# Epilogue rework: ELU, residual sum and layer norm, with the residual added by PE identity matmuls in PSUM

A Trainium2 kernel in raw Bass, reviewed for correctness before it was run.

## The reference

~~~python
import numpy as np
import jax
import jax.numpy as jnp
def _softmax(x, axis=-1):
    return jax.nn.softmax(x, axis=axis)
def _gelu(x):
    return jax.nn.gelu(x, approximate=True)
def _silu(x):
    return jax.nn.silu(x)
def _sigmoid(x):
    return jax.nn.sigmoid(x)
def _layernorm(x, axis=-1, eps=1e-05):
    m = jnp.mean(x, axis=axis, keepdims=True)
    v = jnp.var(x, axis=axis, keepdims=True)
    return (x - m) / jnp.sqrt(v + eps)
def _scatter_add(tgt, idx, src, axis=0):
    return tgt.at[idx].add(src)
def _segment_sum(src, seg, n):
    return jax.ops.segment_sum(src, seg, n)
kernel_name = 'mk_gnn_resnorm_d1_gnn_r8_8cd8c2'
def setup_inputs(seed: int=0):
    np.random.seed(seed)
    _w = jnp.asarray
    def _rec_inputs():
        import jax
        import jax.numpy as jnp
        _gk = jax.random.key(seed)
        x = -0.000202 + 1 * jax.random.normal(jax.random.fold_in(_gk, 1), (6250, 128), jnp.float32)
        _s = jax.random.randint(jax.random.fold_in(_gk, 2), (100000,), 0, 6250, jnp.int32)
        _d = jax.random.randint(jax.random.fold_in(_gk, 3), (100000,), 0, 6250, jnp.int32)
        _loop = jnp.arange(6250, dtype=jnp.int32)
        src = jnp.concatenate([_s, _d, _loop])
        dst = jnp.concatenate([_d, _s, _loop])
        _o = jnp.argsort(dst, stable=True)
        src = src[_o]
        dst = dst[_o]
        edge_attr_128 = -6.47781e-05 + 0.999943 * jax.random.normal(jax.random.fold_in(_gk, 11), (206250, 128), jnp.float32)
        return (x, src, dst, edge_attr_128)
    x, src, dst, edge_attr_128 = _rec_inputs()
    def _L0_gnn_setup():
        import jax, jax.numpy as jnp
        import numpy as np
        N_NODES = 6250
        N_EDGES = 200000
        F = 128
        UNITS = 128
        def leaky_relu2(x):
            return jnp.where(x > 0, x, 0.2 * x)
        def glorot(key, shape):
            lim = np.sqrt(6.0 / (shape[0] + shape[1]))
            return jax.random.uniform(key, shape, jnp.float32, -lim, lim)
        key = jax.random.key(seed)
        ks = jax.random.split(key, 8)
        node = jax.random.normal(ks[0], (N_NODES, F), jnp.float32)
        edge = jax.random.normal(ks[1], (N_EDGES, F), jnp.float32)
        edge_index = jax.random.randint(ks[2], (N_EDGES, 2), 0, N_NODES, jnp.int64)
        W_lin = glorot(ks[3], (F, UNITS))
        b_lin = jnp.zeros((UNITS,), jnp.float32)
        W_att = glorot(ks[4], (2 * F, UNITS))
        b_att = jnp.zeros((UNITS,), jnp.float32)
        w_alpha = glorot(ks[5], (UNITS, 1))
        return {'node': node, 'edge': edge, 'edge_index': edge_index, 'W_lin': W_lin, 'b_lin': b_lin, 'W_att': W_att, 'b_att': b_att, 'w_alpha': w_alpha}
    _L0_gnn_all = _L0_gnn_setup()
    _L0_gnn_in = {k: v for k, v in _L0_gnn_all.items() if k in ('W_lin', 'b_lin', 'W_att', 'b_att', 'w_alpha')}
    del _L0_gnn_all
    return {'x': x, 'src': src, 'dst': dst, 'edge_attr_128': edge_attr_128, 'L0_gnn_W_lin': _L0_gnn_in['W_lin'], 'L0_gnn_b_lin': _L0_gnn_in['b_lin'], 'L0_gnn_W_att': _L0_gnn_in['W_att'], 'L0_gnn_b_att': _L0_gnn_in['b_att'], 'L0_gnn_w_alpha': _L0_gnn_in['w_alpha']}
def reference(x, src, dst, edge_attr_128, L0_gnn_W_lin, L0_gnn_b_lin, L0_gnn_W_att, L0_gnn_b_att, L0_gnn_w_alpha):
    import jax
    import jax.numpy as jnp
    def _L0_gnn_ref(node, edge, edge_index, W_lin, b_lin, W_att, b_att, w_alpha):
        import jax, jax.numpy as jnp
        import numpy as np
        N_NODES = 6250
        N_EDGES = 200000
        F = 128
        UNITS = 128
        def leaky_relu2(x):
            return jnp.where(x > 0, x, 0.2 * x)
        def glorot(key, shape):
            lim = np.sqrt(6.0 / (shape[0] + shape[1]))
            return jax.random.uniform(key, shape, jnp.float32, -lim, lim)
        recv = edge_index[:, 0]
        send = edge_index[:, 1]
        n_in = node[recv]
        n_out = node[send]
        wn_out = n_out @ W_lin + b_lin
        e_ij = leaky_relu2(jnp.concatenate([n_in, n_out], axis=-1) @ W_att + b_att)
        a_ij = (e_ij @ w_alpha)[:, 0]
        seg_max = jax.ops.segment_max(a_ij, recv, num_segments=N_NODES)
        seg_max = jnp.where(jnp.isfinite(seg_max), seg_max, 0.0)
        a_exp = jnp.exp(a_ij - seg_max[recv])
        denom = jax.ops.segment_sum(a_exp, recv, num_segments=N_NODES)
        alpha = a_exp / jnp.maximum(denom[recv], 1e-12)
        n_i = jax.ops.segment_sum(alpha[:, None] * wn_out, recv, num_segments=N_NODES)
        return jax.nn.elu(n_i)
    edge_index_t = jnp.stack([src, dst], axis=1)
    x = _layernorm(x + _L0_gnn_ref(x, edge_attr_128, edge_index_t, L0_gnn_W_lin, L0_gnn_b_lin, L0_gnn_W_att, L0_gnn_b_att, L0_gnn_w_alpha), axis=-1)
    return x
_drawn_inputs = setup_inputs
def setup_inputs(seed=0):
    import zlib
    import numpy as np
    out = dict(_drawn_inputs(seed))
    spreads = {'L0_gnn_b_lin': (0.0, 0.1), 'L0_gnn_b_att': (0.0, 0.8)}
    factors = {}
    for name, (base, spread) in spreads.items():
        noise = np.random.default_rng([zlib.crc32(name.encode()), seed]).standard_normal(out[name].shape)
        drawn = base * np.exp(spread * noise) if base else spread * noise
        out[name] = jnp.asarray(drawn.astype(out[name].dtype))
    for name, factor in factors.items():
        out[name] = (out[name] * factor).astype(out[name].dtype)
    return out
~~~

## The kernel before

This version passed the check below.

Parts that the change does not touch are left out, as marked.

~~~python
from contextlib import ExitStack
import concourse.bass as bass
from concourse import mybir
F32 = mybir.dt.float32
BF16 = mybir.dt.bfloat16
I32 = mybir.dt.int32
ALU = mybir.AluOpType
ACT = mybir.ActivationFunctionType
AX_X = mybir.AxisListType.X
P = 128
BIG = float(2.0 ** 100)
LOW = float(2.0 ** 90)
EPS = 1e-5
SLOPE = 0.2
def gnn_kernel(nc, x, src, dst, w_lin, b_lin, w_att, b_att, w_alpha, out):
    N, F = x.shape
    E = src.shape[0]
    NB = -(-N // P)
    TAIL = N - (NB - 1) * P
    C = 4
    CHUNK = C * P
    PER = 4
    UNIT = P
    U = 8
    R = 2 * F
    PLACE = R + 1
    W = 512
    PIECE = W // 2
    LOCAL = W.bit_length() - 1
    PHASES = LOCAL + P.bit_length() - 1
    UNIT_BITS = UNIT.bit_length() - 1
    PAD_PLACES = NB * (UNIT - 1)
    PROWS = -(-PAD_PLACES // W)
    PC = PROWS * W // P
    PAD_ROW = NB * P
    SENDER_BITS = 13
    BLOCK_BITS = SENDER_BITS + UNIT_BITS
    MARK = 1 << 30
    OPEN = 3
    SETS = OPEN + 1
    WINDOWS = W * P // UNIT
    HALVES = 2
    LEFT = HALVES * (NB - 1)
    KEPT = WINDOWS - LEFT
    NO = KEPT // PER
    LEFT_ROWS = LEFT * UNIT // W
    FULL_ROWS = P - LEFT_ROWS
    FROM = [0] + [W * P + n * FULL_ROWS * W for n in range(OPEN)]
    E_L = E - FROM[OPEN]
    ROWS_L, REST_L = E_L // W, E_L % W
    LEFT_AT = [None] + [FULL_ROWS] * (OPEN - 1) + [ROWS_L + 1]
    PADS_FROM = LEFT_AT[OPEN] + LEFT_ROWS
    NL = -(-((E_L + LEFT * UNIT + PAD_PLACES) // UNIT) // PER)
    NCHS = [NO] * OPEN + [NL]
    BEGIN = [NO * s for s in range(SETS)]
    NCH = sum(NCHS)
    EACH_LEFT = LEFT * UNIT // P
# ... lines 58 to 77 left out
    PAD_AT = ends_in[0]
    SORTED = [(starts_in[runs_of(s) - 1] + stages_of(s, runs_of(s) - 1)) % 2 for s in range(SETS)]
    PREPARING = 3
    COUNTING = 11
    PADDING = 10
    GAP = 1
    LANE_RING = 4
    ROWS_EACH = 8
    ROW_CHUNKS = -(-UNIT // ROWS_EACH)
    RING_S = 2
    COUNTS_S = 4
# ... lines 89 to 97 left out
    SORT_FROM, SORTED_AT = [None, 1], [None]
# ... lines 99 to 114 left out
    blocks_at = {at + 1: s for at, s in senders_at.items()}
    EMPTY_AT = SORTED_AT[OPEN - 1] + 3
    PADS_AT = SORT_FROM[OPEN] + PREPARING + COUNTING + LOCAL * (LOCAL - 1) // 4 + PADDING - 1
    TOTALS_AT = SORT_FROM[OPEN] + PREPARING + COUNTING + 1
    RAW_AT, LAST_AT, COUNT_AT = 12, 20, 23
    entry_at = {BEGIN[s] + 2: s for s in range(OPEN)}
    absent_at = {BEGIN[s] + 4: s for s in range(OPEN)}
    carry_at = {BEGIN[s] + 6: s for s in range(OPEN)}
    GROUPS = PER
    GROUP = KEPT // GROUPS
    boundary_at = {BEGIN[s + 1] - 3: s for s in range(OPEN)}
    group_at = {BEGIN[s] + NO // GROUPS * (g + 1) + 1: (s, g) for s in range(OPEN) for g in range(GROUPS - 1)}
    X_LESS_AT = 100
    single_no = {k: n for n, k in enumerate(range(ROW_CHUNKS - 1, NCH, ROW_CHUNKS))}
    single_of = {n: k for k, n in single_no.items()}
    units_by_pool = {k: [c for c in range(C) if c < C - 1 or k not in single_no] for k in range(NCH)}
    come = [0] * NCH
    for k in range(NCH):
        come[k] = (come[k - U] if k >= U else 0) + 16 * len(units_by_pool[k])
    assert all(at + U + 2 < BEGIN[s] for at, s in senders_at.items())
    assert all(at < BEGIN[s + 1] - 4 for at, s in group_at.items() for s in [s[0]])
    aside_no = {}
    for name in (("rows", 0), ("order", 0), ("cols", 0)):
        aside_no[name] = len(aside_no) + 1
    for k in range(NCH):
# ... lines 140 to 147 left out
    QUADS = -(-NB // 4)
    PAIRS = -(-NB // 2)
    TABLE_BEFORE = [0, 1, 2, 3, 4, 5, 6, 7, 8]
    TABLE_BEHIND = {1: [9, 10], 3: [11, 12], 5: [13, 14], 6: [15], 7: [16, 17], 8: [18, 19], 9: [20, 21], 10: [22, 23]}
    TABLE_LAST = [24]
    table = nc.dram_tensor("qv_table", [(NB + 1) * P, R], F32, kind="Internal").ap()
    flat_table = table.rearrange("n r -> (n r)")
    pads_dram = nc.dram_tensor("pads", [P, PC], F32, kind="Internal").ap()
    sorted_dram = [nc.dram_tensor(f"windows{s}", [WINDOWS, UNIT], F32, kind="Internal").ap() for s in range(OPEN)]
    lanes_dram = [nc.dram_tensor(f"lane_list{s}", [P * W], BF16, kind="Internal").ap() for s in range(SETS)]
    with ExitStack() as ctx:
        def sb(name, shape, dt):
            return ctx.enter_context(nc.sbuf_tensor(name, shape, dt))
        def psum(name, shape, dt):
            return ctx.enter_context(nc.psum_tensor(name, shape, dt))
        def sem(name):
            return ctx.enter_context(nc.semaphore(name))
# ... lines 165 to 261 left out
        stats = spare[:, 0:6 * NB].rearrange("p (b s) -> p b s", s=6)
        moments = spare[:, 6 * NB:8 * NB].rearrange("p (b s) -> p b s", s=2)
        early = rows[:].rearrange("p u c r -> p (u c r)")
        qv_out = early[:, 0:4 * R].rearrange("p (s n r) -> p s n r", s=2, r=R)
        xT = early[:, 4 * R:4 * R + 8 * P].rearrange("p (s c) -> p s c", s=2)
        elu_work = early[:, 0:NB * F].rearrange("p (b f) -> p b f", f=F)
        turned_ps = psum("turned_ps", [P, 4 * CHUNK], F32)
        aside = turned_ps[:, 0:CHUNK]
        weights_ps = turned_ps[:, CHUNK:2 * CHUNK]
        unit_sums_ps = turned_ps[:, 2 * CHUNK:4 * CHUNK].rearrange("p (i c) -> p i c", i=PER)[:, :, 0:F + 1]
        hidden_ps = psum("hidden_ps", [P, 2, CHUNK], F32)
        masked_ps = psum("masked_ps", [P, 2, CHUNK], F32)
        pair_ps = [hidden_ps[:], turned_ps[:, 2 * CHUNK:4 * CHUNK].rearrange("p (n c) -> p n c", n=2)]
        chosen = leaky[:].rearrange("p r e -> p (r e)").bitcast(BF16).rearrange("p (c n) -> p c n", c=PER)
        sender_ints = sloped[:, 0, :].bitcast(I32)
        sender_parts = sloped[:, 1, :].bitcast(BF16).rearrange("p (h n) -> p h n", h=2)
        rows_i = rows_of[:].bitcast(I32)
        kept_i = kept[:].bitcast(I32)
        onehotT_b = onehotT[:].bitcast(BF16).rearrange("p r (e h) -> p r e h", h=2)[:, :, :, 1]
        columns_i = columns[:].bitcast(I32)
        senders_of = senders[:].rearrange("q s (c n) -> q s n c", n=P)
        fresh_at = fresh[:].rearrange("p (u t) -> p u t", t=2)
        new_peaks_at = peaks[:, 2:].rearrange("p (u t) -> p u t", t=2)
        lows_at = lows[:].rearrange("p (u t) -> p u t", t=2)
        filled = sem("filled")
# ... lines 287 to 352 left out
        leaky_ready = sem("leaky_ready")
        masked_done = sem("masked_done")
        unit_low_ready = sem("unit_low_ready")
        new_low_ready = sem("new_low_ready")
        growth_ready = sem("growth_ready")
        weightsT_ready = sem("weightsT_ready")
        weights_done = sem("weights_done")
        weights_ready = sem("weights_ready")
        shrink_ready = sem("shrink_ready")
        low_sums_done = sem("low_sums_done")
        high_sums_done = sem("high_sums_done")
        sums_ready = sem("sums_ready")
        x_less = sem("x_less")
        finish = sem("finish")
        sqrt_done = sem("sqrt_done")
        divided = sem("divided")
        exp_done = sem("exp_done")
        mixed = sem("mixed")
        measured = sem("measured")
        spread = sem("spread")
        normed_a = sem("normed_a")
        normed_v = sem("normed_v")
        stored = sem("stored")
        SLICES = 7
        BY = NB // SLICES
        LEAD = 2
        FILLS = 9
        X_STEP = 4
        assert SLICES * BY == NB
        BATCHES = [(0, 3), (3, 5), (5, 6), (6, 7)]
        LAST_V = 4
        assert BATCHES[-1][1] * BY == NB
        def blocks_of(engine, k, times=1):
            word = nc.values_load_multi_w_load_instructions(
                packed[:, k:k + 1],
                engines=(engine,), min_val=0, max_val=(1 << 30) - 1,
                skip_runtime_bounds_check_because="they are four numbers of blocks of eight bits, each below 64")[1][0]
            turn = times.bit_length() - 1
            return [nc.s_assert_within((word & 63) * times if turn > 8 * n else word >> 8 * n - turn & 63 * times,
                                       0, (NB - 1) * times,
                                       skip_runtime_bounds_check_because="they are numbers of blocks, below NB")
                    for n in range(PER)]
        def rows_at_unit(k, c):
            if c == C - 1 and k in single_no:
                return single_rows[:, single_no[k] % RING_S, :]
            return rows[:, k % U, c, :]
        def fetched_in(n):
            return fetched[n % COUNTS_S], (n // COUNTS_S + 1) * UNIT * 16
        def place(k):
            s = min(k // NO, OPEN)
            return s, k - BEGIN[s]
        block = ctx.enter_context(nc.Block())
        @block.sync
        def _(sp):
            def load_edges(s):
                whole = FULL_ROWS if 0 < s < OPEN else P if s == 0 else ROWS_L
                for side, a in enumerate((src, dst)):
                    sp.dma_start(keys_i[0:whole, side, :],
                                 a[FROM[s]:FROM[s] + whole * W].rearrange("(p c) -> p c", c=W)).then_inc(edges_in[s], 16)
                    if s == OPEN:
                        sp.dma_start(keys_i[ROWS_L:ROWS_L + 1, side, 0:REST_L],
                                     a[E - REST_L:E].rearrange("(p c) -> p c", p=1)).then_inc(edges_in[s], 16)
            load_edges(0)
            sp.wait_ge(filled, 2)
            sp.dma_start(x_sb[:, 0:NB - 1, :],
                         x[0:(NB - 1) * P, :].rearrange("(b p) f -> p b f", p=P)).then_inc(x_in, 16)
            sp.dma_start(x_sb[0:TAIL, NB - 1, :], x[(NB - 1) * P:N, :]).then_inc(x_in, 16)
            for g in range(PAIRS):
                n = min(2, NB - 2 * g)
# ... lines 422 to 426 left out
            def read_kept(s):
                sp.wait_ge(scattered, 64 * (s + 1))
                sp.dma_start(kept[0:NO, :], sorted_dram[s][0:KEPT, :].rearrange("(n c) e -> n (c e)", c=PER)).then_inc(kept_in[s], 16)
                sp.dma_start(firsts[0:GROUP, 0, :].bitcast(F32),
                             sorted_dram[s][0:KEPT, 0:1].rearrange("(g m) e -> m (g e)", m=GROUP), allow_slow_non_contiguous=True).then_inc(firsts_in[s], 16)
                following = sorted_dram[s][1:KEPT + 1, 0:1].rearrange("(g m) e -> m (g e)", m=GROUP)
                sp.dma_start(firsts[0:GROUP - 1, 1, :].bitcast(F32), following[0:GROUP - 1, :],
                             allow_slow_non_contiguous=True).then_inc(firsts_in[s], 16)
                sp.dma_start(firsts[GROUP - 1:GROUP, 1, 0:GROUPS - 1].bitcast(F32),
                             following[GROUP - 1:GROUP, 0:GROUPS - 1], allow_slow_non_contiguous=True).then_inc(firsts_in[s], 16)
            def store_lanes(s):
                sp.wait_ge(lanes_ready, s + 1)
# ... lines 439 to 584 left out
        def _(act):
# ... lines 586 to 635 left out
            def rows_out(s):
# ... lines 637 to 639 left out
                else:
                    act.wait_ge(turned, 2 * (runs_of(0) - 1) + 1)
                    a.activation(rows_of[:], weights_ps, ACT.Copy).then_inc(aside_out, 1)
            def columns_out(s):
                aside_copy(("cols", s), columns[:].rearrange("p (c n) -> p c n", n=P)[:, :, 0:NO],
# ... lines 645 to 648 left out
            def stage_p(k):
                s, n = place(k)
                if n == 0:
                    act.wait_ge(blk_packed, 4 * (s + 1))
                of = blocks_of(mybir.EngineType.Activation, k, F)
                if k >= 2:
                    act.wait_ge(hidden_done, k - 1)
                for c in range(C):
                    last = a.activation(p_unit[:, k % 2, c * F:(c + 1) * F], p_all[:, bass.ds(of[c], F)], ACT.Copy)
                last.then_inc(p_staged, 1)
            def slope(k):
                act.wait_ge(hidden_done, k + 1)
                if k >= 2:
                    act.wait_ge(leaky_ready, k - 1)
                a.activation(sloped[:, k % 2, :], hidden_ps[:, k % 2, :], ACT.Copy, scale=SLOPE).then_inc(sloped_ready, 1)
            def weigh(k):
                if k >= 2:
                    act.wait_ge(weights_done, k - 1)
                act.wait_ge(new_low_ready, k + 1)
                at = place(k)[1] * 2 * PER + 2
                for n in range(PER):
                    unit = slice(n * UNIT, (n + 1) * UNIT)
                    last = a.activation(weightsT[:, k % 2, unit], masked_ps[:, k % 2, unit], ACT.Exp,
                                        bias=peaks[:, at + 2 * n:at + 2 * n + 1])
                last.then_inc(weightsT_ready, 1)
            def lessen(k):
                act.wait_ge(growth_ready, k + 1)
                if k >= 4:
                    act.wait_ge(sums_ready, (k - 3) * PER)
                a.activation(shrink[:, k % 4, :], growth[:, k % 4, :], ACT.Exp, scale=-1.0).then_inc(shrink_ready, 1)
            def copy_weights(k):
                act.wait_ge(weights_done, k + 1)
                if k >= 2:
                    act.wait_ge(high_sums_done, k - 1)
                a.activation(weights[:, k % 2, :], weights_ps, ACT.Copy).then_inc(weights_ready, 1)
            act.wait_ge(p_ready, PAIRS)
            for k in range(2):
                stage_p(k)
# ... lines 687 to 706 left out
            def besides(k):
                if k in turn_at:
                    s, run = turn_at[k]
                    act.wait_ge(aside_ps, aside_no["turn", (s, run)])
                    piece_out(s, run, aside, keys[:, 1 - ends_in[run], :]).then_inc(aside_out, 1)
                if k in rows_at:
# ... lines 713 to 720 left out
                    group_out(*group_at[k])
                if k in boundary_at:
                    s = boundary_at[k]
                    group_out(s, GROUPS - 1)
                    aside_copy(("lows", s), lows_T[:], aside[0:NB, 0:P])
                    aside_copy(("old", s), lows_at[:, 0:NCHS[s + 1] * PER, 0], aside[:, 0:NCHS[s + 1] * PER])
                if COUNT_AT <= k < COUNT_AT + NB:
                    b = k - COUNT_AT
                    act.wait_ge(signed, b + 1)
                    act.wait_ge(raw_ready, 3)
                    a.activation(counting[:], last_blocks[:], ACT.Sign, bias=thresholds[:, b + 1:b + 2],
                                 accum_out=signs[:, b + 1:b + 2]).then_inc(signed, 1)
                b = (k - X_LESS_AT) * X_STEP
                if 0 <= b < NB:
                    at = slice(b, min(b + X_STEP, NB))
                    a.activation(x_sb[:, at, :], x_sb[:, at, :], ACT.Copy, bias=-1.0).then_inc(x_less, 1)
            def group_out(s, g):
                aside_copy(("group", (s, g)), peaks_T[0:GROUP, g, :], aside[0:GROUP, 0:P])
            for k in range(NCH):
                step(k)
            for g in range(SLICES):
                at = slice(g * BY, (g + 1) * BY)
                act.wait_ge(divided, g + 1)
                a.activation(elu_work[:, at, :], sums[:, at, 0:F], ACT.Exp).then_inc(exp_done, 1)
            for n, (first, end) in enumerate(BATCHES):
                at = slice(first * BY, end * BY)
                act.wait_ge(spread, 3 * n + 1)
                a.activation(recip[:, at], recip[:, at], ACT.Sqrt).then_inc(sqrt_done, 1)
                act.wait_ge(spread, 3 * n + 3)
                for b in range(first * BY, min(end * BY, NB - LAST_V)):
                    a.activation(x_sb[:, b, :], x_sb[:, b, :], ACT.Identity, scale=recip[:, b:b + 1],
                                 bias=offset[:, b:b + 1]).then_inc(normed_a, 1)
        @block.tensor
        def _(pe):
            t = nc.tensor
            pe.wait_ge(consts, 6)
            pe.wait_ge(filled, FILLS)
            pe.wait_ge(weights_in, 11 * 16)
            pe.wait_ge(bias_split, 7)
            pe.wait_ge(x_in, 32)
            def turn_x(q):
                if q >= 2:
                    pe.wait_ge(xT_ready, q - 1)
                for n in range(min(4, NB - 4 * q)):
                    mm = t.transpose(masked_ps[:, q % 2, n * P:(n + 1) * P], x_sb[:, 4 * q + n, :], identf[:])
                mm.then_inc(xT_ps, 1)
            def project(g):
                pe.wait_ge(xT_ready, g // 2 + 1)
# ... lines 769 to 771 left out
                for n in range(min(2, NB - 2 * g)):
# ... lines 773 to 775 left out
                    mm = t.matmul(whole, onesb[:], bias_parts[:], start=False, stop=True, skip_group_check=True)
                mm.then_inc(pqv_ps, 1)
            def table_pair(g):
                if g % 2 == 0 and g // 2 + 1 < QUADS:
# ... lines 780 to 786 left out
            for run in range(runs_of(0) - 1):
                for h in (0, 1):
# ... lines 789 to 791 left out
                    for at in range(0, PIECE, P):
                        mm = t.transpose(turned_ps[:, h * CHUNK + at:h * CHUNK + at + P],
                                         keys[:, ends_in[run], h * PIECE + at:h * PIECE + at + P], identf[:])
                    mm.then_inc(turned, 1)
                for g in TABLE_BEHIND.get(run, []):
                    table_pair(g)
            def aside_free(name):
                pe.wait_ge(aside_out, aside_no[name] - 1)
            def turn_rows(s):
# ... lines 801 to 804 left out
                for c in range(C):
                    mm = t.transpose(aside[:, c * P:(c + 1) * P], keys[:, SORTED[s], c * P:(c + 1) * P], identf[:])
                mm.then_inc(aside_ps, 1)
                if s == 0:
                    for c in range(C):
                        mm = t.transpose(weights_ps[:, c * P:(c + 1) * P], keys[:, SORTED[s], c * P:(c + 1) * P], identf[:])
                    mm.then_inc(turned, 1)
            def spread_ranks(s):
                pe.wait_ge(windowed, 7 * s + 7)
                aside_free(("order", s))
                t.matmul(aside, onesf[:], ranks[:], start=True, stop=True).then_inc(aside_ps, 1)
            def turn_kept(s):
                pe.wait_ge(kept_in[s], 16)
                aside_free(("cols", s))
                for c in range(C):
                    mm = t.transpose(aside[:, c * P:c * P + NO], kept[0:NO, c * P:(c + 1) * P], identf[0:NO, 0:NO])
                mm.then_inc(aside_ps, 1)
            def choose_senders():
                pe.wait_ge(aside_out, aside_no["rows", 0])
                pe.wait_ge(parts_made, 5)
                for c in range(PER):
                    pe.wait_ge(chosen_ready, c + 1)
                    for h in (0, 1):
                        mm = t.matmul(weights_ps[:, 0:KEPT], sender_parts[:, h, c * UNIT:(c + 1) * UNIT], chosen[:, c, 0:KEPT],
                                      start=(c == 0 and h == 0), stop=(c == PER - 1 and h == 1))
                mm.then_inc(chosen_ps, 1)
            turn_rows(0)
            spread_ranks(0)
# ... lines 833 to 852 left out
            def mask(k):
# ... lines 854 to 857 left out
                t.matmul(whole, other[:], onehotT_b[:, k % 4, :], start=True, stop=False)
                t.matmul(whole, w_cols[:], leaky[:, k % 2, :], start=False, stop=True).then_inc(masked_done, 1)
            def turn_weights(k):
                pe.wait_ge(weightsT_ready, k + 1)
                if k >= 1:
                    pe.wait_ge(weights_ready, k)
                for c in range(C):
                    mm = t.transpose(weights_ps[:, c * P:(c + 1) * P], weightsT[:, k % 2, c * P:(c + 1) * P], identf[:])
                mm.then_inc(weights_done, 1)
            def unit_sums(k, first, end, done):
                pe.wait_ge(weights_ready, k + 1)
                if k >= 1:
                    pe.wait_ge(sums_ready, (k - 1) * PER + end)
                for c in range(first, end):
                    mm = t.matmul(unit_sums_ps[:, c, :], weights[:, k % 2, c * P:(c + 1) * P],
                                  rows_at_unit(k, c)[:, F:PLACE], start=True, stop=True)
                mm.then_inc(done, 1)
            def low_sums(k):
                unit_sums(k, 0, PER // 2, low_sums_done)
# ... lines 877 to 900 left out
            def besides(k):
                if k in turn_at:
# ... lines 903 to 907 left out
                    for c in range(C):
                        mm = t.transpose(aside[:, c * P:(c + 1) * P], keys[:, ends_in[run], c * P:(c + 1) * P], identf[:])
                    mm.then_inc(aside_ps, 1)
                if k in rows_at:
                    turn_rows(rows_at[k])
# ... lines 913 to 916 left out
                if k == TOTALS_AT:
                    pe.wait_ge(counted, 2 + 2 * 10 + 1)
                    aside_free(("totals", OPEN))
                    t.matmul(aside[:, 0:NB + 1], onesf[:], all_signs[:], start=True, stop=True).then_inc(aside_ps, 1)
                if k in absent_at:
                    s = absent_at[k]
                    pe.wait_ge(lasts_ready, s + 1)
                    aside_free(("absent", s))
                    for g in range(GROUPS):
                        mm = t.matmul(aside[0:NB, 0:1], last_of[0:GROUP, g, :], onesf[0:GROUP, 0:1],
                                      start=(g == 0), stop=(g == GROUPS - 1))
                    mm.then_inc(aside_ps, 1)
                if k in group_at:
                    turn_peaks(*group_at[k])
                if k in boundary_at:
# ... lines 932 to 935 left out
                    for g in range(GROUPS):
                        t.matmul(aside[0:NB, 0:P], last_of[0:GROUP, g, :], peaks_T[0:GROUP, g, :], start=(g == 0), stop=False)
                    t.matmul(aside[0:NB, 0:P], carry[:], lows_T[:], start=False, stop=True).then_inc(aside_ps, 1)
                    pe.wait_ge(unit_block_ready, s + 1)
                    aside_free(("old", s))
                    units = NCHS[s + 1] * PER
                    t.matmul(aside[:, 0:units], lows_T[:], unit_block[:, 0:units], start=True, stop=True).then_inc(aside_ps, 1)
            def turn_peaks(s, g):
                pe.wait_ge(new_low_ready, BEGIN[s] + NO // GROUPS * (g + 1))
                aside_free(("group", (s, g)))
                t.transpose(aside[0:GROUP, 0:P], new_peaks_at[:, g * GROUP:(g + 1) * GROUP, 0], identf[:]).then_inc(aside_ps, 1)
            for k in range(NCH):
                step(k)
        @block.vector
        def _(dve):
            v = nc.vector
            v.memset(bias_f[:], 0.0).then_inc(filled, 1)
            v.memset(x_sb[:, NB - 1, :], 0.0).then_inc(filled, 1)
            v.memset(identf[:], 0.0).then_inc(filled, 1)
            v.memset(other[:], -BIG).then_inc(filled, 1)
            v.memset(onesf[:], 1.0).then_inc(filled, 1)
            v.memset(onesb[:], 1.0).then_inc(filled, 1)
            v.memset(pad_rows[:], 0.0).then_inc(filled, 1)
            v.memset(single_rows[:, :, R:PLACE], 1.0).then_inc(filled, 1)
            v.memset(peaks[:, 0:1], 0.5 * BIG).then_inc(filled, 1)
            dve.wait_ge(consts, 4)
            v.tensor_copy(part_f[:], part_i[:]).then_inc(consts_v, 1)
            v.tensor_copy(window_no[:], window_i[:]).then_inc(consts_v, 1)
            v.tensor_scalar(thresholds[:], block_i[:], -1.0, 0.5, ALU.mult, ALU.add).then_inc(consts_v, 1)
            v.tensor_scalar(bit_i[:], part_i[:], 1, None, ALU.bitwise_and).then_inc(consts_v, 1)
            v.tensor_copy(block_f[:], block_i[:]).then_inc(consts_v, 1)
            v.memset(signs[:, 0:1], float(W)).then_inc(signed, 1)
            dve.wait_ge(consts_v, 4)
            v.tensor_scalar(row_sign[:], bit_i[:], -2.0, 1.0, ALU.mult, ALU.add).then_inc(consts_v, 1)
            v.tensor_scalar(pad_row_bit[:], pad_i[:], LOCAL, 1, ALU.arith_shift_right, ALU.bitwise_and).then_inc(pad_steps, 1)
            v.tensor_scalar(pad_col[:], pad_i[:], W - 1, None, ALU.bitwise_and).then_inc(pad_steps, 1)
            dve.wait_ge(pad_steps, 2)
            v.tensor_scalar(pad_up[:], pad_col[:], -2.0, float(W - 1), ALU.mult, ALU.add).then_inc(pad_steps, 1)
            v.tensor_scalar(pad_turn[:], pad_row_bit[:], -1.0, 1.0, ALU.mult, ALU.add).then_inc(pad_steps, 1)
            v.tensor_scalar(pad_sign[:], pad_row_bit[:], 2.0, -1.0, ALU.mult, ALU.add).then_inc(pad_steps, 1)
            dve.wait_ge(pad_steps, 5)
            v.tensor_tensor(pad_up[:], pad_up[:], pad_turn[:], ALU.mult).then_inc(pad_steps, 1)
            dve.wait_ge(pad_steps, 6)
            v.tensor_tensor(pad_up[:], pad_up[:], pad_i[:], ALU.add).then_inc(pad_steps, 1)
            dve.wait_ge(pad_steps, 7)
            v.tensor_copy(pad_col[:], pad_up[:]).then_inc(pad_steps, 1)
# ... lines 982 to 988 left out
            def pack_keys(s, packing):
                first, second = keys_i[packing, 0, :], keys_i[packing, 1, :]
                v.tensor_scalar(first, first, SENDER_BITS, MARK, ALU.logical_shift_left, ALU.bitwise_or).then_inc(prepared[s], 1)
                dve.wait_ge(prepared[s], 1)
                v.tensor_tensor(first, first, second, ALU.bitwise_or).then_inc(prepared[s], 1)
            def sign_rows(s):
                dve.wait_ge(prepared[s], 2)
                v.tensor_scalar(keys[:, 0, :], keys[:, 0, :], row_sign[:], None, ALU.mult).then_inc(prepared[s], 1)
            def make_pad_rows():
                dve.wait_ge(weights_in, 11 * 16)
                dve.wait_ge(filled, FILLS)
                v.tensor_scalar(pad_rows[:, 0:F], w_row[:], 0.0, -2.0 * LOW, ALU.is_gt, ALU.mult).then_inc(pad_rows_ready, 1)
                dve.wait_ge(pad_rows_ready, 1)
                v.tensor_scalar(pad_rows[:, 0:F], pad_rows[:, 0:F], LOW, None, ALU.add).then_inc(pad_rows_ready, 2)
                v.tensor_scalar(w_cols[:], onesf[:], w_col[:], None, ALU.mult).then_inc(w_cols_ready, 1)
            def compare(src, dst, dist):
                ins, outs = [x.rearrange("p (m t d) -> p m t d", t=2, d=dist) for x in (src, dst)]
# ... lines 1006 to 1013 left out
            def find_windows(s):
                n = 7 * s
                dve.wait_ge(aside_ps if s == 0 else aside_out, aside_no["rows", s])
                windows = (aside if s == 0 else rows_of[:]).rearrange("p (c e) -> p c e", c=PER)
                v.tensor_reduce(limits[:, 0, :], windows, AX_X, ALU.max).then_inc(windowed, 1)
                v.tensor_reduce(limits[:, 1, :], windows, AX_X, ALU.min).then_inc(windowed, 1)
                dve.wait_ge(windowed, n + 2)
                v.tensor_scalar(limit_blocks[:], limits[:].bitcast(I32), BLOCK_BITS, 63, ALU.arith_shift_right,
# ... lines 1022 to 1025 left out
                v.scalar_tensor_tensor(out=rank_block[:], in0=mixed_up[:], scalar=64.0, in1=limit_blocks[:, 0, :],
                                       op0=ALU.mult, op1=ALU.max).then_inc(windowed, 1)
                dve.wait_ge(windowed, n + 5)
                v.scalar_tensor_tensor(out=rank[:], in0=rank_block[:], scalar=float(WINDOWS), in1=window_no[:],
                                       op0=ALU.mult, op1=ALU.add).then_inc(windowed, 1)
                dve.wait_ge(windowed, n + 6)
                v.tensor_tensor(ranks[:].rearrange("p (c n) -> p c n", c=PER), identf[:].unsqueeze(1).to_broadcast([P, PER, P]),
                                rank[:].unsqueeze(2).to_broadcast([P, PER, P]), ALU.mult).then_inc(windowed, 1)
            def find_places(s, half):
                dve.wait_ge(aside_ps, aside_no["order", s])
                if half:
                    dve.wait_ge(ranked, 3 * s + 2)
                for c in (0, 1) if half == 0 else (2, 3):
                    last = v.tensor_scalar(lower[:, c % 2, :], aside, rank[:, c:c + 1], None, ALU.is_lt, ALU.add,
                                           accum_out=place_f[:, c:c + 1])
                    last.then_inc(aside_out if c == PER - 1 else ranked, 1)
                if half:
                    dve.wait_ge(ranked, 3 * (s + 1))
# ... lines 1044 to 1367 left out
            def new_peaks(k):
# ... lines 1369 to 1378 left out
                v.tensor_tensor_scan(peaks[:, at + 1:at + 1 + 2 * PER], fresh[:, k * (2 * PER):(k + 1) * (2 * PER)],
                                     lows[:, at:at + 2 * PER], first, ALU.max, ALU.min).then_inc(new_low_ready, 1)
            def grow(k):
                dve.wait_ge(new_low_ready, k + 1)
# ... lines 1383 to 1387 left out
            def add_sums(k, i, of):
# ... lines 1389 to 1396 left out
                v.scalar_tensor_tensor(out=at, in0=at, scalar=shrink[:, k % 4, i:i + 1], in1=unit_sums_ps[:, i, :],
                                       op0=ALU.mult, op1=ALU.add).then_inc(sums_ready, 1)
            make_onehot(0)
            for k in range(4):
# ... lines 1401 to 1451 left out
                if k + 2 < NCH:
                    grow(k + 2)
                if k + 5 < NCH:
                    make_onehot(k + 5)
                add_sums(k, 3, of)
            for k in range(NCH):
                step(k)
            dve.wait_ge(sums_ready, NCH * PER)
            v.tensor_scalar(recip[:], sums[:, :, F], 1e-12, None, ALU.max).then_inc(finish, 1)
            dve.wait_ge(finish, 1)
            v.reciprocal(recip[:], recip[:]).then_inc(finish, 1)
            dve.wait_ge(finish, 2)
            for g in range(SLICES):
                at = slice(g * BY, (g + 1) * BY)
                n = sums[:, at, 0:F]
                v.tensor_tensor(n, n, recip[:, at].unsqueeze(2).to_broadcast([P, BY, F]), ALU.mult).then_inc(divided, 1)
            dve.wait_ge(x_less, -(-NB // X_STEP))
            for n, (first, end) in enumerate(BATCHES):
                for g in range(first, end):
                    at = slice(g * BY, (g + 1) * BY)
                    y = x_sb[:, at, :]
                    dve.wait_ge(exp_done, g + 1)
                    v.scalar_tensor_tensor(out=y, in0=elu_work[:, at, :], scalar=1.0, in1=y,
                                           op0=ALU.min, op1=ALU.add).then_inc(mixed, 1)
                    dve.wait_ge(mixed, 2 * g + 1)
                    v.scalar_tensor_tensor(out=y, in0=sums[:, at, 0:F], scalar=0.0, in1=y,
                                           op0=ALU.max, op1=ALU.add).then_inc(mixed, 1)
                    dve.wait_ge(mixed, 2 * g + 2)
                    for b in range(g * BY, (g + 1) * BY):
                        last = v.bn_stats(stats[:, b, :], x_sb[:, b, :])
                    last.then_inc(measured, 1)
                    dve.wait_ge(measured, 2 * g + 1)
                    for b in range(g * BY, (g + 1) * BY):
                        last = v.bn_aggr(moments[:, b, :], stats[:, b, :])
                    last.then_inc(measured, 1)
                at = slice(first * BY, end * BY)
                dve.wait_ge(measured, 2 * end)
                v.tensor_scalar(recip[:, at], moments[:, at, 1], EPS, None, ALU.add).then_inc(spread, 1)
                dve.wait_ge(sqrt_done, n + 1)
                v.reciprocal(recip[:, at], recip[:, at]).then_inc(spread, 1)
                dve.wait_ge(spread, 3 * n + 2)
                v.scalar_tensor_tensor(out=offset[:, at], in0=moments[:, at, 0], scalar=-1.0, in1=recip[:, at],
                                       op0=ALU.mult, op1=ALU.mult).then_inc(spread, 1)
            for b in range(NB - LAST_V, NB):
                v.tensor_scalar(x_sb[:, b, :], x_sb[:, b, :], moments[:, b, 0:1], recip[:, b:b + 1],
                                ALU.subtract, ALU.mult).then_inc(normed_v, 1)
_INS = ["x", "src", "dst", "L0_gnn_W_lin", "L0_gnn_b_lin", "L0_gnn_W_att", "L0_gnn_b_att", "L0_gnn_w_alpha"]
def kernel(**inputs):
    import numpy as _np
    import concourse.bacc as _bacc
    from concourse import mybir as _mybir
    from concourse.bass_utils import run_bass_kernel_spmd as _run
    nc = _bacc.Bacc("TRN2", target_bir_lowering=False, num_devices=1)
    arrays, args = {}, []
    for name in _INS:
        a = _np.ascontiguousarray(inputs[name])
        arrays[f"in_{name}"] = a
        args.append(nc.dram_tensor(f"in_{name}", a.shape, _mybir.dt.from_np(a.dtype), kind="ExternalInput").ap())
    shape = inputs["x"].shape
    args.append(nc.dram_tensor("out_0", shape, F32, kind="ExternalOutput").ap())
# ... lines 1512 to 1515 left out
~~~

## The change

The change shortens the tail of the kernel after the edge loop. The division by the softmax denominator is folded into ScalarE's `Exp` as a per-partition scale, and ELU becomes `max(n, min(exp(n), 1) - 1)`. The residual `x + elu` moves from VectorE to the idle TensorE, as two identity matmuls accumulating into PSUM banks that the edge loop no longer needs. The layer norm then reads its input from PSUM, seven blocks to a place and four places in rotation, so the three engines work on different slices at once.

~~~diff
--- before.py
+++ after.py
@@ -123,9 +123,8 @@
     GROUPS = PER
     GROUP = KEPT // GROUPS
     boundary_at = {BEGIN[s + 1] - 3: s for s in range(OPEN)}
     group_at = {BEGIN[s] + NO // GROUPS * (g + 1) + 1: (s, g) for s in range(OPEN) for g in range(GROUPS - 1)}
-    X_LESS_AT = 100
     single_no = {k: n for n, k in enumerate(range(ROW_CHUNKS - 1, NCH, ROW_CHUNKS))}
     single_of = {n: k for k, n in single_no.items()}
     units_by_pool = {k: [c for c in range(C) if c < C - 1 or k not in single_no] for k in range(NCH)}
     come = [0] * NCH
@@ -270,8 +269,10 @@
         weights_ps = turned_ps[:, CHUNK:2 * CHUNK]
         unit_sums_ps = turned_ps[:, 2 * CHUNK:4 * CHUNK].rearrange("p (i c) -> p i c", i=PER)[:, :, 0:F + 1]
         hidden_ps = psum("hidden_ps", [P, 2, CHUNK], F32)
         masked_ps = psum("masked_ps", [P, 2, CHUNK], F32)
+        y_places = [turned_ps[:, 0:2 * CHUNK], turned_ps[:, 2 * CHUNK:4 * CHUNK],
+                    hidden_ps[:].rearrange("p n c -> p (n c)"), masked_ps[:].rearrange("p n c -> p (n c)")]
         pair_ps = [hidden_ps[:], turned_ps[:, 2 * CHUNK:4 * CHUNK].rearrange("p (n c) -> p n c", n=2)]
         chosen = leaky[:].rearrange("p r e -> p (r e)").bitcast(BF16).rearrange("p (c n) -> p c n", c=PER)
         sender_ints = sloped[:, 0, :].bitcast(I32)
         sender_parts = sloped[:, 1, :].bitcast(BF16).rearrange("p (h n) -> p h n", h=2)
@@ -361,14 +362,14 @@
         shrink_ready = sem("shrink_ready")
         low_sums_done = sem("low_sums_done")
         high_sums_done = sem("high_sums_done")
         sums_ready = sem("sums_ready")
-        x_less = sem("x_less")
         finish = sem("finish")
         sqrt_done = sem("sqrt_done")
-        divided = sem("divided")
         exp_done = sem("exp_done")
-        mixed = sem("mixed")
+        clipped = sem("clipped")
+        elu_ready = sem("elu_ready")
+        summed = sem("summed")
         measured = sem("measured")
         spread = sem("spread")
         normed_a = sem("normed_a")
         normed_v = sem("normed_v")
@@ -376,12 +377,11 @@
         SLICES = 7
         BY = NB // SLICES
         LEAD = 2
         FILLS = 9
-        X_STEP = 4
         assert SLICES * BY == NB
         BATCHES = [(0, 3), (3, 5), (5, 6), (6, 7)]
-        LAST_V = 4
+        LAST_V = 3
         assert BATCHES[-1][1] * BY == NB
         def blocks_of(engine, k, times=1):
             word = nc.values_load_multi_w_load_instructions(
                 packed[:, k:k + 1],
@@ -400,8 +400,10 @@
             return fetched[n % COUNTS_S], (n // COUNTS_S + 1) * UNIT * 16
         def place(k):
             s = min(k // NO, OPEN)
             return s, k - BEGIN[s]
+        def y_ps(b, n=1):
+            return y_places[b // BY % len(y_places)][:, b % BY * F:(b % BY + n) * F]
         block = ctx.enter_context(nc.Block())
         @block.sync
         def _(sp):
             def load_edges(s):
@@ -729,27 +731,24 @@
                     act.wait_ge(signed, b + 1)
                     act.wait_ge(raw_ready, 3)
                     a.activation(counting[:], last_blocks[:], ACT.Sign, bias=thresholds[:, b + 1:b + 2],
                                  accum_out=signs[:, b + 1:b + 2]).then_inc(signed, 1)
-                b = (k - X_LESS_AT) * X_STEP
-                if 0 <= b < NB:
-                    at = slice(b, min(b + X_STEP, NB))
-                    a.activation(x_sb[:, at, :], x_sb[:, at, :], ACT.Copy, bias=-1.0).then_inc(x_less, 1)
             def group_out(s, g):
                 aside_copy(("group", (s, g)), peaks_T[0:GROUP, g, :], aside[0:GROUP, 0:P])
             for k in range(NCH):
                 step(k)
+            act.wait_ge(finish, 2)
             for g in range(SLICES):
-                at = slice(g * BY, (g + 1) * BY)
-                act.wait_ge(divided, g + 1)
-                a.activation(elu_work[:, at, :], sums[:, at, 0:F], ACT.Exp).then_inc(exp_done, 1)
+                for b in range(g * BY, (g + 1) * BY):
+                    last = a.activation(elu_work[:, b, :], sums[:, b, 0:F], ACT.Exp, scale=recip[:, b:b + 1])
+                last.then_inc(exp_done, 1)
             for n, (first, end) in enumerate(BATCHES):
                 at = slice(first * BY, end * BY)
                 act.wait_ge(spread, 3 * n + 1)
                 a.activation(recip[:, at], recip[:, at], ACT.Sqrt).then_inc(sqrt_done, 1)
                 act.wait_ge(spread, 3 * n + 3)
                 for b in range(first * BY, min(end * BY, NB - LAST_V)):
-                    a.activation(x_sb[:, b, :], x_sb[:, b, :], ACT.Identity, scale=recip[:, b:b + 1],
+                    a.activation(x_sb[:, b, :], y_ps(b), ACT.Identity, scale=recip[:, b:b + 1],
                                  bias=offset[:, b:b + 1]).then_inc(normed_a, 1)
         @block.tensor
         def _(pe):
             t = nc.tensor
@@ -945,8 +944,23 @@
                 aside_free(("group", (s, g)))
                 t.transpose(aside[0:GROUP, 0:P], new_peaks_at[:, g * GROUP:(g + 1) * GROUP, 0], identf[:]).then_inc(aside_ps, 1)
             for k in range(NCH):
                 step(k)
+            def add_up(a, g, start):
+                for first, n in ((0, 4), (4, BY - 4)):
+                    b = g * BY + first
+                    mm = t.matmul(y_ps(b, n), identf[:], a[:, b:b + n, :].rearrange("p b f -> p (b f)"), start=start, stop=not start,
+                                  skip_group_check=True)
+                return mm
+            pe.wait_ge(finish, 1)
+            for g in range(len(y_places)):
+                add_up(x_sb, g, True)
+            for g in range(SLICES):
+                if g >= len(y_places):
+                    pe.wait_ge(normed_a, (g - len(y_places) + 1) * BY)
+                    add_up(x_sb, g, True)
+                pe.wait_ge(elu_ready, g + 1)
+                add_up(elu_work, g, False).then_inc(summed, 1)
         @block.vector
         def _(dve):
             v = nc.vector
             v.memset(bias_f[:], 0.0).then_inc(filled, 1)
@@ -1460,31 +1474,32 @@
             v.tensor_scalar(recip[:], sums[:, :, F], 1e-12, None, ALU.max).then_inc(finish, 1)
             dve.wait_ge(finish, 1)
             v.reciprocal(recip[:], recip[:]).then_inc(finish, 1)
             dve.wait_ge(finish, 2)
-            for g in range(SLICES):
+            def elu(g):
                 at = slice(g * BY, (g + 1) * BY)
-                n = sums[:, at, 0:F]
-                v.tensor_tensor(n, n, recip[:, at].unsqueeze(2).to_broadcast([P, BY, F]), ALU.mult).then_inc(divided, 1)
-            dve.wait_ge(x_less, -(-NB // X_STEP))
+                dve.wait_ge(exp_done, g + 1)
+                v.tensor_scalar(elu_work[:, at, :], elu_work[:, at, :], 1.0, -1.0, ALU.min, ALU.add).then_inc(clipped, 1)
+                dve.wait_ge(clipped, g + 1)
+                for b in range(g * BY, (g + 1) * BY):
+                    last = v.scalar_tensor_tensor(out=elu_work[:, b, :], in0=sums[:, b, 0:F], scalar=recip[:, b:b + 1],
+                                                  in1=elu_work[:, b, :], op0=ALU.mult, op1=ALU.max)
+                last.then_inc(elu_ready, 1)
+            def measure(g):
+                dve.wait_ge(summed, g + 1)
+                for b in range(g * BY, (g + 1) * BY):
+                    last = v.bn_stats(stats[:, b, :], y_ps(b))
+                last.then_inc(measured, 1)
+                dve.wait_ge(measured, 2 * g + 1)
+                for b in range(g * BY, (g + 1) * BY):
+                    last = v.bn_aggr(moments[:, b, :], stats[:, b, :])
+                last.then_inc(measured, 1)
+            elu(0)
             for n, (first, end) in enumerate(BATCHES):
                 for g in range(first, end):
-                    at = slice(g * BY, (g + 1) * BY)
-                    y = x_sb[:, at, :]
-                    dve.wait_ge(exp_done, g + 1)
-                    v.scalar_tensor_tensor(out=y, in0=elu_work[:, at, :], scalar=1.0, in1=y,
-                                           op0=ALU.min, op1=ALU.add).then_inc(mixed, 1)
-                    dve.wait_ge(mixed, 2 * g + 1)
-                    v.scalar_tensor_tensor(out=y, in0=sums[:, at, 0:F], scalar=0.0, in1=y,
-                                           op0=ALU.max, op1=ALU.add).then_inc(mixed, 1)
-                    dve.wait_ge(mixed, 2 * g + 2)
-                    for b in range(g * BY, (g + 1) * BY):
-                        last = v.bn_stats(stats[:, b, :], x_sb[:, b, :])
-                    last.then_inc(measured, 1)
-                    dve.wait_ge(measured, 2 * g + 1)
-                    for b in range(g * BY, (g + 1) * BY):
-                        last = v.bn_aggr(moments[:, b, :], stats[:, b, :])
-                    last.then_inc(measured, 1)
+                    if g + 1 < SLICES:
+                        elu(g + 1)
+                    measure(g)
                 at = slice(first * BY, end * BY)
                 dve.wait_ge(measured, 2 * end)
                 v.tensor_scalar(recip[:, at], moments[:, at, 1], EPS, None, ALU.add).then_inc(spread, 1)
                 dve.wait_ge(sqrt_done, n + 1)
@@ -1492,9 +1507,9 @@
                 dve.wait_ge(spread, 3 * n + 2)
                 v.scalar_tensor_tensor(out=offset[:, at], in0=moments[:, at, 0], scalar=-1.0, in1=recip[:, at],
                                        op0=ALU.mult, op1=ALU.mult).then_inc(spread, 1)
             for b in range(NB - LAST_V, NB):
-                v.tensor_scalar(x_sb[:, b, :], x_sb[:, b, :], moments[:, b, 0:1], recip[:, b:b + 1],
+                v.tensor_scalar(x_sb[:, b, :], y_ps(b), moments[:, b, 0:1], recip[:, b:b + 1],
                                 ALU.subtract, ALU.mult).then_inc(normed_v, 1)
 _INS = ["x", "src", "dst", "L0_gnn_W_lin", "L0_gnn_b_lin", "L0_gnn_W_att", "L0_gnn_b_att", "L0_gnn_w_alpha"]
 def kernel(**inputs):
     import numpy as _np
~~~

## The check

The check is the build for the chip, then a run in the instruction-level simulator with its race detector on. The run must end, and the outputs must be finite and agree with the reference within bounds. The ways it can end:

A. it passes
B. a data race: two accesses to the same memory (SBUF, PSUM or DRAM) that nothing orders, a PSUM bank conflict among them
C. a semaphore race: a wait that different increments can meet, or an increment or clear that is not ordered with a wait and can change what the wait sees
D. deadlock or hang: instructions wait on each other for ever, whether the build finds the cycle, the simulator stops, or the run times out
E. NaN or inf turns up in an output or on the way
F. wrong values: finite, but they differ from the reference by more than the check allows
G. a read of memory that was never written or still holds another tile's data, or an access out of bounds
H. the build refuses the kernel: no space, an operand or instruction that the hardware rules do not allow, or a check of the builder such as low-precision accumulation
I. the chip stops the program with an error

## The review, before the run

Sizes: NB = 49, BY = 7, SLICES = 7. `turned_ps` has 4 banks, `hidden_ps` 2 and `masked_ps` 2, which is all of PSUM. Each entry of `y_places` is 1024 fp32, so two whole banks.

**PSUM handover from the edge loop.** PE starts writing after `pe.wait_ge(finish, 1)`. VectorE raises `finish` only after `sums_ready >= NCH * PER`. That closes its own reads of `unit_sums_ps`, `masked_ps` and `hidden_ps`. ScalarE's last reads (`slope`, `weigh`, `copy_weights`) lie on the dependency chain of the last sums. Its older `aside` copies precede `weights_ready` in ScalarE's program order. Safe.

**Accumulation bits.** `add_up` splits a slice at 4 blocks: columns 0–511 are bank 0, columns 512–895 are bank 1. No matmul crosses a bank, and N is at most 512. Each bank gets one `start=True` from x and one `start=False` from ELU on the same columns. No other start falls in that bank in between, because the four slices opened early use eight different banks.

**Reuse of places.** Slices 4, 5 and 6 reuse places 0, 1 and 2 after `normed_a` reaches 7, 14 and 21. ScalarE's first batch gives exactly 21. VectorE's `bn_stats` on those slices precede `spread`, which ScalarE waits for, so they are covered too.

**Bank conflicts.**
- While ScalarE normalises slices 1 and 2 (places 1, 2), VectorE measures slice 3 or 4 (places 3, 0).
- While ScalarE does slices 3 and 4 (places 3, 0), VectorE measures 5 and 6 (places 1, 2).
- At the end both engines read slice 6. With `LAST_V = 3`, ScalarE reads blocks 42–45 (bank 0) and VectorE reads 46–48 (bank 1). The old value 4 would have put block 45 in ScalarE's bank.

**Deadlock.** `elu(g + 1)` runs before `measure(g)`. PE finishes slices 0–3 with `elu_ready` 1–4 and then needs `normed_a >= 7`. That needs batch 0, hence `summed >= 3` and `exp_done >= 4`, both already reachable. `measure(4)` needs `summed` 5, which needs `elu_ready` 5, raised before `measure(3)`. `measure(6)` needs `elu_ready` 7, raised before `measure(5)`. There is no cycle.

**Counts.** `exp_done`, `clipped`, `elu_ready` and `summed` rise once per slice. `measured` rises twice per slice and `spread` three times per batch. Each semaphore is raised by one engine.

**`recip`.** It holds 1/denominator, then variance. ScalarE's `Exp` and VectorE's ELU read the first meaning. The batch overwrite covers only slices `first..end-1`, whose `exp_done` VectorE has already waited for. `elu(end)` reads columns outside that range.

**`elu_work` over `rows`.** ScalarE writes after `finish >= 2`, so after every PE read of `rows`. In-place clip and max are separated by `clipped`; PE waits for `elu_ready`.

**`x_sb`.** PE's reads precede `summed`, and the normalised writes come after `spread`. It is no longer reduced by 1, which matches the new ELU form.

**Non-finite spread.** An identity matmul contracts over partitions, so one NaN or inf in a dead row would spoil its whole column. Rows 106–127 of block 48 are zeroed in `x_sb` by `v.memset(x_sb[:, NB - 1, :], 0.0)`. Their sums look finite: an absent receiver should give 0 * 1e12 = 0, and pads carry zero values. As arithmetic alone, even an infinite exponential is clipped to 0 before PE sees it, but an inf on the way would itself be outcome E.

**Numerics and legality.** For n > 0 the max is n; for n ≤ 0, exp(n) − 1 ≥ n. Multiplying by 1.0 and adding zeros preserves the fp32 values. The Trainium skill's PSUM page lets VectorE and ScalarE read PSUM and allows VectorE one PSUM tensor input; `bn_stats` and the final `tensor_scalar` each have one.

Least trust goes to the output stores, which are not shown and must follow `LAST_V` from 4 to 3. A fixed count there would hang or race. The constant is named, so the stores very likely use it.

Chances: A 88%, B 4%, C 1%, D 2%, E 1%, F 1%, G 1%, H 2%, I 0%.

Forecast: A.

## The result

The version passed the check. It also gave the right result on a Trainium2 chip.

## An earlier try

An earlier version of this change failed with a data race:

~~~text
PsumBankConflict: PSUM bank conflict (core 0): Activation READ(hidden_ps) and the earlier DVE READ(hidden_ps) both use PSUM bank 4, partitions 0-31, and nothing orders them: the earlier instruction is DVE instruction #5235 and engine Activation is only synchronized with DVE instructions through #5234. Two engines may not access one 2048-byte PSUM bank within the same 32-partition quadrant at the same time, reads included and whether or not their bytes overlap (here partitions 0-127 on DVE and 0-127 on Activation): the bank is one single-ported RAM per partition and the hardware does not arbitrate. On trn2 the NEFF runs to completion and NRT reports TRAINIUM_NC_ERROR_TYPE_PSUM_COLLISION (NRT_EXEC_COMPLETED_WITH_ERR, code 1004), a colliding read can return corrupted data and a colliding Activation or DVE write is mostly dropped; measured for every pairing of a PE write, an Activation read or write and a DVE read or write in one block, clean across quadrants and across banks. Order the two with a semaphore wait, or put them on different banks. (neuron-cc's scheduler fences such pairs, in a pass concourse does not run; Tile serializes the accesses to each PSUM bank.)
[cut]
~~~

From that version to this one:

~~~diff
--- before.py
+++ after.py
@@ -374,19 +374,19 @@
         normed_a = sem("normed_a")
         normed_v = sem("normed_v")
         stored = sem("stored")
         SLICES = 7
         BY = NB // SLICES
         LEAD = 2
         FILLS = 9
         assert SLICES * BY == NB
         BATCHES = [(0, 3), (3, 5), (5, 6), (6, 7)]
-        LAST_V = 4
+        LAST_V = 3
         assert BATCHES[-1][1] * BY == NB
         def blocks_of(engine, k, times=1):
             word = nc.values_load_multi_w_load_instructions(
                 packed[:, k:k + 1],
                 engines=(engine,), min_val=0, max_val=(1 << 30) - 1,
                 skip_runtime_bounds_check_because="they are four numbers of blocks of eight bits, each below 64")[1][0]
             turn = times.bit_length() - 1
             return [nc.s_assert_within((word & 63) * times if turn > 8 * n else word >> 8 * n - turn & 63 * times,
                                        0, (NB - 1) * times,
~~~

## Which parts matter

Each of these was run through the same check:

- the change without its part at lines 751 to 949 (from `a.activation(x_sb[:, b, :], x_sb[:, b, :], ACT.Identity, scale=recip[:`) of the kernel before: deadlocked ("DeadlockException: Deadlock detected! / simulate(): machine quiescent with 29 timeline(s) still parked — deadlock: /   core 0 I-17441: parked on SemWait { wait: SyncWait { sync_type: semaphore, id: 220, ant_name: Some("normed_a"), wait_mode: sem_ge_imm, wait_value: Some(21), wait_reg: None }, receive_overhead_ns: 0 }")

## Why

The riskiest places are where two engines, or two uses of one place, meet in the same PSUM bank.

**The last slice.** Slice 6 (blocks 42–48) sits in place 6 % 4 = 2, which is `hidden_ps`. Blocks 42–45 fill its first bank (columns 0–511) and blocks 46–48 lie in its second (columns 512–895). After the last `spread`, ScalarE normalises blocks up to `min(end * BY, NB - LAST_V)` while VectorE normalises from `NB - LAST_V`. Nothing orders these two loops.

With `LAST_V = 3` the border is block 46, exactly the bank border. With 4, VectorE also reads block 45, at columns 384–511 of the bank where ScalarE reads 42–44. The earlier try had that value and failed: "Activation READ(hidden_ps) and the earlier DVE READ(hidden_ps) both use PSUM bank 4". Changing this one number removed the failure, so the runs decide this point. The Trainium skill's PSUM page states the rule: two reads by different engines in one bank and quadrant also collide, even on disjoint columns.

**Reuse of places.** Slices 4, 5 and 6 open their places with `add_up(x_sb, g, True)` only after `pe.wait_ge(normed_a, (g - len(y_places) + 1) * BY)`, that is 7, 14 and 21. ScalarE's first batch supplies those 21. `bn_stats` for slices 0–2 comes earlier, because ScalarE waits for `spread`, which follows it. Without the wait, PE could overwrite a slice that ScalarE has not finished reading (not run).

**Progress.** The first batch holds three slices, fewer than the four places. VectorE therefore reaches `spread` after `measure(2)` without needing a reused place. With a first batch of five slices, VectorE would stop in `measure(4)` on `summed`. PE would stop on `normed_a` before adding slice 4, and ScalarE on the `spread` that comes after `measure(4)`: a cycle (not run).

**The sums.** The split at `((0, 4), (4, BY - 4))` keeps each matmul in one bank. For each slice, each of its two banks gets one `start=True` from x and one `start=False` from ELU, on the same columns. A start on the ELU pass would discard x (not run).

**The semaphore `summed`.** It is raised only by the new PE code. In the run without the part at lines 751 to 949, ScalarE's exponentials need only `finish`, so they can run. VectorE runs `elu(0)` and `elu(1)`, then waits in `measure(0)` for `summed >= 1`, which has no source. The adds to `spread` stand later in VectorE's program. ScalarE therefore never passes its first `spread` wait, and `normed_a` stays at 0.

The tool shows a waiter for `normed_a` at 21. PE's own such wait is removed in that run, so this one stands in code left out above, presumably the output stores. The run shows that the code that raises `summed` is needed. It says nothing of the values.

**`recip` and `elu_work`.** The overwrite of `recip[:, at]` touches only slices whose `exp_done` VectorE has already waited for. `clipped` separates the clip from the max, and `elu_ready` holds PE until the max is written.

No run isolates the accumulation flags, the `finish` waits or the rows past the last node. They rest on the code and the overall pass. The code of the output stores is not printed.

## On a chip

This version also gave the right result on a Trainium2 chip, so the pass is confirmed there for the run made. By the Trainium skill's PSUM page, a bank collision does not stall: the run ends with status 1004, and reads can return wrong data. One correct chip run therefore does not by itself prove ordering under every timing; that rests on the race detector and the waits in the code.

## The review in hindsight

The forecast was right. The deciding step was working out slice 6 by banks: "ScalarE reads blocks 42–45 (bank 0) and VectorE reads 46–48 (bank 1). The old value 4 would have put block 45 in ScalarE's bank." The earlier try failed in just that way, and the one-number change cleared it.

The counts for `normed_a` (7, 14, 21, all from the first batch) and the order of `elu` and `measure` also held, since the run ended.

One bullet was inexact: VectorE measures slice 6 only after `sqrt_done` reaches 3, which in ScalarE's program follows slices 3 and 4, so it overlaps slice 5 (place 1) instead; the banks still differ. At least two statements went further than anything shown. "Multiplying by 1.0 and adding zeros preserves the fp32 values" is supported only as agreement within the check's bounds, not as exactness. The finite sums in dead rows were argued from pads and absent receivers whose code is partly left out; the pass agrees but does not isolate the point. Trusting the unseen stores least was reasonable, because they must follow `LAST_V`.

## What to carry to other kernels

When an elementwise tail moves from SBUF to PSUM, recheck every split of work between ScalarE and VectorE by bank. A split that only divides columns must fall on a 2 KiB bank border or be ordered by a semaphore, because two unordered reads by different engines of one bank and quadrant already count as a conflict. When places rotate, check with numbers that the release of each place does not depend on a later use of it. For each newly awaited semaphore, find the code that raises it: the run without that code deadlocked.
